# A change to a kernel

A Trainium2 kernel in Tile for eight cores. Each change is traced through the code before it is run; then its result is given, and at the end why.

## The inputs

From the reference program:

~~~python
kernel_name = 'mk_conv_seq_d2_conv_nchw96_r2_13c71b'
~~~

The reference program's inputs, by name, type and shape, before any split over the cores:

~~~text
x: bfloat16 [16, 48, 32, 32]
L0_conv_fc1_w: bfloat16 [48, 48]
L0_conv_fc1_b: bfloat16 [48]
L0_conv_fc1_s: bfloat16 [48]
L0_conv_fc1_t: bfloat16 [48]
L0_conv_ew: bfloat16 [96, 96]
L0_conv_eb: bfloat16 [96]
L0_conv_es: bfloat16 [96]
L0_conv_et: bfloat16 [96]
L0_conv_fc2_w: bfloat16 [48, 96]
L0_conv_fc2_b: bfloat16 [48]
L0_conv_fc2_s: bfloat16 [48]
L0_conv_fc2_t: bfloat16 [48]
L1_conv_w_f: bfloat16 [192, 96, 3, 3]
L1_conv_b_f: bfloat16 [192]
L1_conv_w_b: bfloat16 [192, 96, 3, 3]
L1_conv_b_b: bfloat16 [192]
L1_conv_w_proj: bfloat16 [48, 96]
L1_conv_gamma: bfloat16 [48]
L1_conv_beta: bfloat16 [48]
~~~

## The kernel

This version passes the check below.

~~~python
import numpy as np
from concourse import mybir
import concourse.bass as bass
F32 = mybir.dt.float32
BF = mybir.dt.bfloat16
U32 = mybir.dt.uint32
U16 = mybir.dt.uint16
AF = mybir.ActivationFunctionType
OP = mybir.AluOpType
AX = mybir.AxisListType
def input_shard_spec():
    return {"x": (("core_a", "core_b", "hbm"), None, None, None)}
def _consts():
    p = np.arange(128)
    eye = np.eye(128, dtype=np.float32)
    off = {}
    cols = []
    n = 0
    def put(name, a):
        nonlocal n
        off[name] = (n, n + a.shape[1])
        cols.append(a.astype(np.float32))
        n += a.shape[1]
    put("I", eye)
    put("IH", 0.5 * eye)
    put("IQ", 0.25 * eye)
    put("ONE", np.ones((128, 128)))
    i2 = (p[:, None] % 64 == np.arange(64)[None]).astype(np.float32)
    put("NEG", -64.0 * i2)
    put("I2", i2)
    put("BO", -0.5 * (p[:, None] // 64 == p[None] // 64))
    put("MK", (p[:, None] % 8 == np.arange(8)[None]).astype(np.float32))
    sel = np.zeros((128, 8, 128), np.float32)
    for q in range(128):
        sel[q, (q % 64) // 8, (q // 64) * 64:(q // 64) * 64 + 64] = 1
    put("SEL", sel.reshape(128, 1024))
    r = np.zeros((128, 2, 128), np.float32)
    r[np.arange(48), 0, np.arange(48)] = 1
    r[np.arange(48), 1, 64 + np.arange(48)] = 1
    put("R", r.reshape(128, 256))
    cb = np.concatenate(cols, 1)
    import ml_dtypes
    cb = cb.astype(ml_dtypes.bfloat16)
    cmb = ((p[:, None] % 64 == p[None] % 64) & (p[:, None] % 64 < 48)) / 16.0
    cf = np.concatenate([eye, (p % 64)[:, None], cmb], 1).astype(np.float32)
    return cb, off, cf
def kernel(tc, ins, outs):
    nc = tc.nc
    out = outs[0][:, :, :, :]
    pe, act, dve, pool, sp = nc.tensor, nc.scalar, nc.vector, nc.gpsimd, nc.sync
    cbn, off, cfn = _consts()
    cbd = nc.inline_tensor(cbn, "kcb")
    cfd = nc.inline_tensor(cfn, "kcf")
    ins = {k: v[tuple(slice(None) for _ in v.shape)] for k, v in ins.items()}
    x = ins["x"]
    with tc.tile_pool(name="c", bufs=1) as cp, tc.tile_pool(name="w", bufs=2) as wp, \
            tc.tile_pool(name="z", bufs=2, space=bass.MemoryType.PSUM) as zp, \
            tc.tile_pool(name="ps", bufs=6, space=bass.MemoryType.PSUM) as pp:
        def ps(name):
            return pp.tile([128, 512], F32, name=name, tag="w")
        x2 = cp.tile([96, 2, 32, 32], BF, name="x2")
        xs = x.rearrange("b c h w -> c b (h w)")
        for d in range(2):
            (sp if d == 0 else act).dma_start(out=x2[48 * d:48 * d + 48].rearrange("c b h w -> c b (h w)"), in_=xs)
        cb = cp.tile([128, cbn.shape[1]], BF, name="cb")
        prm = cp.tile([128, 24], BF, name="prm")
        dve.memset(prm[:], 0.0)
        fw = cp.tile([48, 48], BF, name="fw")
        sp.dma_start(out=fw[:], in_=ins["L0_conv_fc1_w"])
        col = {}
        def pcol(name, key, rows, eng, n):
            i = len(col)
            col[name] = i
            for r0 in rows:
                eng.dma_start(out=prm[r0:r0 + n, i:i + 1], in_=ins[key].unsqueeze(1))
        pcol("fs", "L0_conv_fc1_s", (0,), act, 48)
        pcol("fb", "L0_conv_fc1_b", (0,), act, 48)
        pcol("ft", "L0_conv_fc1_t", (0,), act, 48)
        sp.dma_start(out=cb[:], in_=cbd[:])
        cf = cp.tile([128, cfn.shape[1]], F32, name="cf")
        sp.dma_start(out=cf[:], in_=cfd[:])
        ewt = cp.tile([96, 96], BF, name="ewt")
        act.dma_start(out=ewt[:], in_=ins["L0_conv_ew"])
        pcol("es", "L0_conv_es", (0,), act, 96)
        pcol("eb", "L0_conv_eb", (0,), act, 96)
        pcol("et", "L0_conv_et", (0,), act, 96)
        f2w = cp.tile([48, 96], BF, name="f2w")
        sp.dma_start(out=f2w[:], in_=ins["L0_conv_fc2_w"])
        wraw = cp.tile([128, 4 * 864], BF, name="wraw")
        for d, k in enumerate(("L1_conv_w_f", "L1_conv_w_b")):
            src = ins[k].rearrange("(g o) i a b -> o g (i a b)", g=4)
            dst = wraw[:].rearrange("p (g f) -> p g f", g=4)
            pool.dma_start(out=dst[64 * d:64 * d + 48], in_=src)
        pcol("s2", "L0_conv_fc2_s", (0, 64), pool, 48)
        pcol("b2", "L0_conv_fc2_b", (0, 64), pool, 48)
        pcol("t2", "L0_conv_fc2_t", (0, 64), pool, 48)
        pcol("ga", "L1_conv_gamma", (0, 64), pool, 48)
        pcol("be", "L1_conv_beta", (0, 64), pool, 48)
        wpj = cp.tile([48, 128], BF, name="wpj")
        dve.memset(wpj[:], 0.0)
        sp.dma_start(out=wpj[:].rearrange("o (d c) -> o d c", d=2)[:, :, 0:48],
                     in_=ins["L1_conv_w_proj"].rearrange("o (d c) -> o d c", d=2))
        def C(name, rows=slice(None), shape=None):
            a, b = off[name]
            return cb[rows, a:b]
        def P(name, n=128):
            return prm[0:n, col[name]:col[name] + 1]
        I = C("I")
        IF = cf[:, 0:128]
        jcol = cf[:, 128:129]
        CMB = cf[:, 129:257]
        x1 = cp.tile([128, 32, 2, 34], BF, name="x1")
        hs = cp.tile([128, 32, 2, 34], BF, name="hs")
        WX = cp.tile([128, 3, 4, 128], BF, name="WX")
        WH = cp.tile([128, 3, 4, 128], BF, name="WH")
        BT = cp.tile([128, 2, 8, 128], BF, name="BT")
        WcT = cp.tile([96, 3, 128], BF, name="WcT")
        F = cp.tile([96, 2, 128], BF, name="F")
        PJ = cp.tile([128, 2, 128], BF, name="PJ")
        xn = cp.tile([128, 2, 8, 48], F32, name="xn")
        pool.memset(WcT[:], 0.0)
        pool.memset(BT[:], 0.0)
        pool.memset(F[:], 0.0)
        pool.memset(WX[:], 0.0)
        pool.memset(WH[:], 0.0)
        pool.memset(x1[:], 0.0)
        pool.memset(x1[32:64], 0.5)
        pool.memset(hs[:], 0.0)
        pool.memset(PJ[:], 0.0)
        weffb = cp.tile([48, 49], F32, name="weffb")
        dve.tensor_scalar(weffb[:, 0:48], fw[:], P("fs", 48), None, OP.mult)
        dve.tensor_scalar(weffb[:, 48:49], P("fb", 48), P("fs", 48), P("ft", 48), OP.mult, OP.add)
        whm = cp.tile([48, 96], BF, name="whm")
        dve.tensor_copy(whm[:, 0:48], weffb[:, 0:48])
        dve.tensor_tensor(whm[:, 48:96], weffb[:, 0:48], whm[:, 0:48], OP.subtract)
        db = cp.tile([48, 48], F32, name="db")
        dgb = cp.tile([48, 2, 48], BF, name="dgb")
        dve.tensor_scalar(db[:], IF[0:48, 0:48], weffb[:, 48:49], None, OP.mult)
        dve.tensor_copy(dgb[:, 0], db[:])
        dve.tensor_tensor(dgb[:, 1], db[:], dgb[:, 0], OP.subtract)
        pw = ps("pw")
        pe.matmul(pw[0:96, 0:48], lhsT=whm[:], rhs=I[0:48, 0:48], start=True, stop=True)
        W1T = cp.tile([96, 48], BF, name="W1T")
        act.copy(W1T[:], pw[0:96, 0:48])
        x2v = x2[:].rearrange("c b (wr r) (wc k) -> c b wr r wc k", wr=4, wc=4)
        WR = [(0, 3), (1, 2)]
        xw = cp.tile([96, 2, 8, 2, 64], BF, name="xw")
        for hf in range(2):
            for w in range(2):
                for b in range(2):
                    o_ = xw[:, hf, 4 * b:4 * b + 4, w, :].rearrange("p q (r k) -> p r q k", r=8)
                    i_ = x2v[:, b, WR[hf][w]]
                    if hf == 1:
                        pool.tensor_copy(o_, i_)
                    elif w == 0:
                        dve.tensor_copy(o_, i_)
                    else:
                        act.copy(o_, i_)
        def pair_ap(hf, p):
            return xw[:, hf, p].rearrange("p w n -> p (w n)")
        ss = cp.tile([128, 16], F32, name="ss")
        nods = []
        for hf in range(2):
            nd = ps("nd")
            ndv = nd[:, 0:384].rearrange("p (q c) -> p q c", q=8)
            for j in range(2):
                pe.matmul(ndv, lhsT=C("ONE")[0:48], rhs=dgb[:, j].unsqueeze(1).to_broadcast([48, 8, 48]),
                          start=(j == 0), stop=False, skip_group_check=True)
            for p in range(8):
                pe.matmul(ndv[:, p], lhsT=pair_ap(hf, p), rhs=W1T[:], start=False, stop=True, skip_group_check=True)
            sq = wp.tile([128, 384], F32, name="sq")
            act.activation(sq[:], nd[:, 0:384], AF.Square)
            dve.tensor_reduce(ss[:, hf * 8:hf * 8 + 8], sq[:].rearrange("p (q c) -> p q c", q=8), AX.X, OP.add)
            nods.append(ndv)
        mx = cp.tile([128, 16], F32, name="mx")
        rn = cp.tile([128, 16], F32, name="rn")
        sqv = cp.tile([128, 16], F32, name="sqv")
        dve.tensor_scalar(mx[:], ss[:], 1e-24, None, OP.max)
        act.activation(mx[:], mx[:], AF.Sqrt)
        dve.reciprocal(rn[:], mx[:])
        dve.tensor_scalar(sqv[:], ss[:], 1e24, 1.0, OP.mult, OP.min)
        Gs = []
        for hf in range(2):
            dve.tensor_tensor(xn[:, hf], nods[hf], rn[:, hf * 8:hf * 8 + 8].unsqueeze(2).to_broadcast([128, 8, 48]), OP.mult)
            Dq = wp.tile([128, 8, 64], BF, name="Dq")
            pool.tensor_tensor(Dq[:], C("I2").unsqueeze(1).to_broadcast([128, 8, 64]),
                               sqv[:, hf * 8:hf * 8 + 8].unsqueeze(2).to_broadcast([128, 8, 64]), OP.mult)
            pt = ps("pt")
            ptv = pt[:].rearrange("p (q n) -> p q n", q=8)
            for p in range(8):
                for w in range(2):
                    r = slice(64 * w, 64 * w + 64)
                    pe.matmul(ptv[64 * w:64 * w + 48, p], lhsT=xn[r, hf, p, :], rhs=IF[r, r], start=True, stop=True)
            xnT = wp.tile([128, 8, 64], F32, name="xnT")
            for w in range(2):
                r = slice(64 * w, 64 * w + 48)
                (act.copy if w == 0 else dve.tensor_copy)(xnT[r], ptv[r])
            G = ps("G")
            Gv = G[:].rearrange("p (q m) -> p q m", q=8)
            pe.matmul(Gv, lhsT=I, rhs=C("NEG").unsqueeze(1).to_broadcast([128, 8, 64]), start=True, stop=False, skip_group_check=True)
            pe.matmul(Gv, lhsT=C("BO"), rhs=Dq[:], start=False, stop=False, skip_group_check=True)
            for p in range(8):
                for w in range(2):
                    a = xnT[64 * w:64 * w + 48, p]
                    pe.matmul(Gv[64 * w:64 * w + 64, p], lhsT=a, rhs=a, start=False, stop=True, skip_group_check=True)
            Gs.append(Gv)
        esb = cp.tile([96, 1], F32, name="esb")
        dve.tensor_scalar(esb[:], P("eb", 96), P("es", 96), P("et", 96), OP.mult, OP.add)
        pe1 = ps("pe1")
        for j in range(2):
            pe.matmul(pe1[0:48, j * 96:j * 96 + 96], lhsT=ewt[:, 48 * j:48 * j + 48], rhs=I[0:96, 0:96], start=True, stop=True)
        eT = cp.tile([48, 3, 96], F32, name="eT")
        act.copy(eT[:, 2], pe1[0:48, 0:96])
        act.copy(eT[:, 1], pe1[0:48, 96:192])
        dve.tensor_tensor(eT[:, 0], eT[:, 2], eT[:, 1], OP.subtract)
        pe2 = ps("pe2")
        for j in range(3):
            pe.matmul(pe2[0:96, 49 * j:49 * j + 49], lhsT=eT[:, j], rhs=weffb[:], start=True, stop=True)
        wc = cp.tile([96, 3, 49], F32, name="wc")
        dve.tensor_scalar(wc[:].rearrange("p a b -> p (a b)"), pe2[0:96, 0:147], P("es", 96), None, OP.mult)
        whl = cp.tile([96, 3, 96], BF, name="whl")
        dve.tensor_copy(whl[:, :, 0:48], wc[:, :, 0:48])
        dve.tensor_tensor(whl[:, :, 48:96], wc[:, :, 0:48], whl[:, :, 0:48], OP.subtract)
        bA = cp.tile([96, 1], F32, name="bA")
        dve.tensor_tensor(bA[:], wc[:, 2, 48:49], esb[:], OP.add)
        pe3 = ps("pe3")
        for j in range(3):
            pe.matmul(pe3[0:96, 96 * j:96 * j + 96], lhsT=whl[:, j], rhs=I[0:96, 0:96], start=True, stop=True)
        act.copy(WcT[:, :, 0:96], pe3[0:96, 0:288].rearrange("p (a b) -> p a b", a=3))
        f2s = cp.tile([48, 96], BF, name="f2s")
        dve.tensor_scalar(f2s[:], f2w[:], P("s2", 48), None, OP.mult)
        be2 = cp.tile([112, 1], F32, name="be2")
        dve.tensor_scalar(be2[:], P("b2", 112), P("s2", 112), P("t2", 112), OP.mult, OP.add)
        pf = ps("pf")
        pe.matmul(pf[0:96, 0:48], lhsT=f2s[:], rhs=I[0:48, 0:48], start=True, stop=True)
        act.copy(F[:, 0, 0:48], pf[0:96, 0:48])
        act.copy(F[:, 1, 64:112], pf[0:96, 0:48])
        pj = ps("pj")
        pe.matmul(pj[:, 0:48], lhsT=wpj[:], rhs=C("IH")[0:48, 0:48], start=True, stop=True)
        act.copy(PJ[0:48, 0, 0:48], pj[0:48, 0:48])
        act.copy(PJ[64:112, 0, 64:112], pj[64:112, 0:48])
        act.copy(PJ[0:48, 1, 64:112], pj[0:48, 0:48])
        act.copy(PJ[64:112, 1, 0:48], pj[64:112, 0:48])
        def l0_half(hf):
            Gv = Gs[hf]
            v8 = wp.tile([128, 8, 8], F32, name="v8")
            i8 = wp.tile([128, 8, 8], U32, name="i8")
            for p in range(8):
                dve.max(v8[:, p], Gv[:, p])
            for p in range(8):
                dve.max_index(i8[:, p], v8[:, p], Gv[:, p])
            ib = wp.tile([128, 64], BF, name="ib")
            dve.tensor_copy(ib[:], i8[:].rearrange("p a b -> p (a b)"))
            pi = ps("pi")
            for w in range(2):
                r = slice(64 * w, 64 * w + 64)
                pe.matmul(pi[r, 0:64], lhsT=ib[r, :], rhs=I[r, r], start=True, stop=True)
            D = wp.tile([128, 8, 64], BF, name="D")
            dve.tensor_tensor(D[:], pi[:, 0:64].unsqueeze(1).to_broadcast([128, 8, 64]),
                              C("MK").unsqueeze(2).to_broadcast([128, 8, 64]), OP.mult)
            for q in range(2):
                pb = ps("pbt")
                for p in range(4):
                    pe.matmul(pb[:, p * 96:p * 96 + 96], lhsT=pair_ap(hf, 4 * q + p), rhs=WcT[:, 1, 0:96], start=True, stop=True)
                act.copy(BT[:, hf, 4 * q:4 * q + 4, 0:96], pb[:, 0:384].rearrange("p (a b) -> p a b", a=4))
            gs = wp.tile([96, 2, 512], BF, name="gs")
            for w in range(2):
                pself = ps("pself")
                for b in range(2):
                    pe.matmul(pself[:, 256 * b:256 * b + 256], lhsT=WcT[:, 2], rhs=x2v[:, b, WR[hf][w]].rearrange("c r w k -> c (r w k)"), start=True, stop=True)
                act.activation(gs[:, w], pself[0:96, :], AF.Gelu, bias=bA[:])
            hm = wp.tile([96, 2, 2, 8, 32], BF, name="hm")
            for p in range(8):
                b, wc_ = divmod(p, 4)
                pb = ps("pbc")
                pe.matmul(pb[:], lhsT=C("SEL")[:, 128 * p:128 * p + 128], rhs=D[:].rearrange("p a b -> p (a b)"), start=True, stop=True)
                OH = wp.tile([128, 512], BF, name="OH")
                dve.tensor_scalar(OH[:], pb[:], jcol, None, OP.is_equal)
                gl = wp.tile([96, 2, 512], BF, name="gl")
                for w in range(2):
                    r = slice(64 * w, 64 * w + 64)
                    pg = ps("pg")
                    pe.matmul(pg[:].rearrange("p (k n) -> p k n", k=8), lhsT=WcT[:, 0],
                              rhs=xw[:, hf, p, w].unsqueeze(1).to_broadcast([96, 8, 64]),
                              start=True, stop=False, skip_group_check=True)
                    pe.matmul(pg[:], lhsT=BT[r, hf, p], rhs=OH[r, :], start=False, stop=True, skip_group_check=True)
                    act.activation(gl[:, w], pg[0:96, :], AF.Gelu, bias=bA[:])
                t1 = wp.tile([96, 2, 256], BF, name="t1")
                dve.tensor_tensor(t1[:], gl[:, :, 0:256], gl[:, :, 256:512], OP.max)
                t2 = wp.tile([96, 2, 128], BF, name="t2")
                dve.tensor_tensor(t2[:], t1[:, :, 0:128], t1[:, :, 128:256], OP.max)
                for w in range(2):
                    dve.tensor_tensor(hm[:, w, b, :, 8 * wc_:8 * wc_ + 8],
                                      t2[:, w, 0:64].rearrange("p (r c) -> p r c", r=8),
                                      t2[:, w, 64:128].rearrange("p (r c) -> p r c", r=8), OP.max)
            hmf = hm[:].rearrange("p w b r k -> p w (b r k)")
            dve.tensor_tensor(hmf, hmf, gs[:], OP.max)
            for sw in range(2):
                po = ps("po")
                for k in range(2):
                    w = k ^ sw
                    pe.matmul(po[:], lhsT=F[:, k], rhs=hmf[:, w], start=(k == 0), stop=False, skip_group_check=True)
                for k in range(2):
                    w = k ^ sw
                    for b in range(2):
                        pe.matmul(po[:, 256 * b:256 * b + 256], lhsT=C("R")[0:48, 128 * k:128 * k + 128],
                                  rhs=x2v[0:48, b, WR[hf][w]].rearrange("c r w k -> c (r w k)"), start=False, stop=(k == 1), skip_group_check=True)
                for k in range(2):
                    wr = WR[hf][k ^ sw]
                    rows = slice(64 * k, 64 * k + 48)
                    src = po[rows, :].rearrange("p (b r w) -> p r b w", b=2, r=8)
                    if k == 0:
                        dst = x1[rows, 8 * wr:8 * wr + 8, :, 1:33]
                    else:
                        s0 = 31 - 8 * wr
                        dst = x1[rows, s0 - 7:s0 + 1, :, 1:33][:, ::-1]
                    for b in range(2):
                        if k == 0:
                            act.activation(dst[:, :, b], src[:, :, b], AF.Identity, bias=be2[rows])
                        else:
                            dve.tensor_scalar(dst[:, :, b], src[:, :, b], be2[rows], None, OP.add)
        l0_half(0)
        for d, k in enumerate(("L1_conv_b_f", "L1_conv_b_b")):
            bsrc = ins[k].rearrange("(u g o) -> u g o", u=1, g=4)
            sp.dma_start(out=WX[48:49, 1, :, 64 * d:64 * d + 48], in_=bsrc)
            sp.dma_start(out=WX[49:50, 1, 2, 64 * d:64 * d + 48], in_=bsrc[:, 2])
        GORD = [0, 1, 2, 3]
        for xh, Wd in ((0, WX), (1, WH)):
            for kw in range(3):
                pl = ps("pl")
                for g in range(4):
                    o0 = g * 864 + xh * 432
                    sc = ("IH" if g != 2 else "I") if xh == 0 else ("IQ" if g != 2 else "IH")
                    for d in range(2):
                        r = slice(64 * d, 64 * d + 48)
                        src = wraw[r, o0:o0 + 432].rearrange("p (i k) -> p i k", k=9)[:, :, 3 + kw]
                        pe.matmul(pl[r, g * 48:g * 48 + 48], lhsT=src, rhs=C(sc)[r, 64 * d:64 * d + 48], start=True, stop=True)
                plv = pl[:, 0:192].rearrange("p (g o) -> p g o", g=4)
                act.copy(Wd[0:48, kw, :, 0:48], plv[0:48])
                dve.tensor_copy(Wd[64:112, kw, :, 64:112], plv[64:112])
        l0_half(1)
        ysb = cp.tile([128, 2, 16, 32], BF, name="ysb")
        pool.memset(ysb[96:128], 0.0)
        st6 = cp.tile([112, 4, 6], F32, name="st6")
        T = wp.tile([112, 4, 64], F32, name="T")
        dve.memset(T[:], 0.0)
        z = None
        yp = None
        for t in range(32):
            if t % 2 == 0:
                z = zp.tile([128, 2, 4, 64], F32, name="z")
                for g in range(4):
                    for kw in (1, 0, 2):
                        pe.matmul(z[:, :, g].rearrange("p s (b w) -> p s b w", b=2), lhsT=WX[0:112, kw, g], rhs=x1[0:112, t:t + 2, :, kw:kw + 32],
                                  start=(kw == 1 and g == 0), stop=False, skip_group_check=True)
            zt = z[:, t % 2]
            if t > 0:
                for g in range(4):
                    for kw in range(3):
                        pe.matmul(zt[:, g].rearrange("p (b w) -> p b w", b=2), lhsT=WH[0:112, kw, g], rhs=hs[0:112, t - 1, :, kw:kw + 32],
                                  start=False, stop=(kw == 2), skip_group_check=True)
            og = wp.tile([112, 64], F32, name="og")
            act.activation(T[:, 0:3], zt[0:112, 0:3], AF.Tanh)
            act.activation(og[:], zt[0:112, 3], AF.Tanh)
            uv = wp.tile([112, 2, 64], F32, name="uv")
            dve.scalar_tensor_tensor(uv[:], T[:, 0:2], 1.0, T[:, 2:4], OP.add, OP.mult)
            Tn = wp.tile([112, 4, 64], F32, name="T")
            dve.scalar_tensor_tensor(Tn[:, 3], uv[:, 1], 0.5, uv[:, 0], OP.mult, OP.add)
            th = wp.tile([112, 64], F32, name="th")
            act.activation(th[:], Tn[:, 3], AF.Tanh, scale=0.5)
            dve.scalar_tensor_tensor(hs[0:112, t, :, 1:33], og[:].rearrange("p (b w) -> p b w", b=2), 1.0,
                                     th[:].rearrange("p (b w) -> p b w", b=2), OP.add, OP.mult)
            T = Tn
            if t >= 16:
                s = t - 16
                if s % 4 == 0:
                    yp = ps("yp")
                yv = yp[:, 64 * (s % 4):64 * (s % 4) + 64].rearrange("p (b w) -> p b w", b=2)
                pe.matmul(yv, lhsT=PJ[0:112, 0], rhs=hs[0:112, t, :, 1:33], start=True, stop=False, skip_group_check=True)
                pe.matmul(yv, lhsT=PJ[0:112, 1], rhs=hs[0:112, 31 - t, :, 1:33], start=False, stop=True, skip_group_check=True)
                if s % 4 == 3:
                    dve.bn_stats(st6[:, s // 4], yp[0:112, 0:256])
                    act.copy(ysb[0:112, :, s - 3:s + 1, :].rearrange("p b s w -> p s b w"),
                             yp[0:112, 0:256].rearrange("p (s b w) -> p s b w", s=4, b=2))
        mv = cp.tile([112, 2], F32, name="mv")
        dve.bn_aggr(mv[:], st6[:])
        msq = cp.tile([112, 1], F32, name="msq")
        dve.tensor_tensor(msq[:], mv[:, 0:1], mv[:, 0:1], OP.mult)
        snd = cp.tile([128, 2], F32, name="snd")
        dve.memset(snd[:], 0.0)
        dve.tensor_copy(snd[0:112, 0:1], mv[:, 0:1])
        dve.tensor_tensor(snd[0:112, 1:2], mv[:, 1:2], msq[:], OP.add)
        xg = cp.tile([128, 2, 16, 32], BF, name="xg")
        dve.memset(xg[:], 0.0)
        for b in range(2):
            pool.tensor_copy(xg[0:112, b], x1[0:112, 16:32, b, 1:33])
        ally = cp.tile([128, 8, 1024], BF, name="ally")
        allx = cp.tile([128, 8, 1024], BF, name="allx")
        alls = cp.tile([128, 8, 2], F32, name="alls")
        with tc.collective(replica_groups=[list(range(8))], shared_outs=[ally[:], allx[:], alls[:]], sems=3) as cc:
            inc0 = cc.remote_dma_broadcast_einops(allx[:], xg[:].rearrange("p b s w -> p (b s w)"), remote_sem=cc.sems[0], repeat="R p f -> S p R f")
            inc1 = cc.remote_dma_broadcast_einops(ally[:], ysb[:].rearrange("p b s w -> p (b s w)"), remote_sem=cc.sems[1], repeat="R p f -> S p R f")
            inc2 = cc.remote_dma_broadcast_einops(alls[:], snd[:], remote_sem=cc.sems[2], repeat="R p f -> S p R f")
            cc.wait_inc(cc.sems[0], 16, acquire=[allx[:]])
            cc.wait_inc(cc.sems[1], 16, acquire=[ally[:]])
            cc.wait_inc(cc.sems[2], 16, acquire=[alls[:]])
        ssum = cp.tile([128, 2], F32, name="ssum")
        dve.tensor_reduce(ssum[:], alls[:].rearrange("p r f -> p f r"), AX.X, OP.add)
        pst = ps("pst")
        pe.matmul(pst[:, 0:2], lhsT=CMB, rhs=ssum[:], start=True, stop=True)
        gst = cp.tile([128, 2], F32, name="gst")
        dve.tensor_copy(gst[:], pst[:, 0:2])
        va = cp.tile([128, 4], F32, name="va")
        dve.tensor_tensor(va[:, 0:1], gst[:, 0:1], gst[:, 0:1], OP.mult)
        dve.tensor_tensor(va[:, 1:2], gst[:, 1:2], va[:, 0:1], OP.subtract)
        dve.tensor_scalar(va[:, 1:2], va[:, 1:2], 1e-5, None, OP.add)
        mh = cp.tile([128, 1], F32, name="mh")
        dve.memset(mh[:], -0.5)
        pool.tensor_tensor(va[:, 2:3], va[:, 1:2], mh[:], OP.pow)
        sb = cp.tile([128, 2], F32, name="sb")
        dve.tensor_tensor(sb[:, 0:1], va[:, 2:3], P("ga"), OP.mult)
        dve.tensor_tensor(va[:, 3:4], sb[:, 0:1], gst[:, 0:1], OP.mult)
        dve.tensor_tensor(sb[:, 1:2], P("be"), va[:, 3:4], OP.subtract)
        ov = out.rearrange("(r b) c h w -> c r b (h w)", r=8)
        for r in range(8):
            yr = wp.tile([112, 1024], BF, name="yr")
            act.activation(yr[:], ally[0:112, r], AF.Relu, scale=sb[0:112, 0:1], bias=sb[0:112, 1:2])
            fr = wp.tile([112, 2, 16, 32], BF, name="fr")
            dve.tensor_tensor(fr[0:48].rearrange("p b s w -> p (b s w)"), yr[0:48], allx[0:48, r], OP.add)
            for b in range(2):
                a0 = yr[64:112, 512 * b:512 * b + 512].rearrange("p (s w) -> p s w", s=16)
                a1 = allx[64:112, r, 512 * b:512 * b + 512].rearrange("p (s w) -> p s w", s=16)
                dve.tensor_tensor(fr[64:112, b][:, ::-1], a0, a1, OP.add)
            sp.dma_start(out=ov[:, r, :, 512:1024], in_=fr[0:48].rearrange("p b s w -> p b (s w)"))
            act.dma_start(out=ov[:, r, :, 0:512], in_=fr[64:112].rearrange("p b s w -> p b (s w)"))
~~~

## The check

Each version is built for the chip and then run in the instruction-level simulator with its race detector on. The run must end, and the outputs must be finite and agree with the reference within bounds. A version can fail by a data race, a semaphore race, a deadlock, NaN or inf, wrong values, a read of memory that it has not written, or a refusal by the build. The simulator fills memory that was never written with NaN and refuses most reads of bytes that still belong to an earlier tile. Tile gives a tile its slot at its first write; tiles of one tag take their slots in the order in which the code first writes them, while other ready work may be reordered; a deadlock over slots is found when the kernel is built.

## Change 1, to the kernel above

~~~diff
--- before.py
+++ after.py
@@ -33,6 +33,7 @@
     sel = np.zeros((128, 8, 128), np.float32)
     for q in range(128):
         sel[q, (q % 64) // 8, (q // 64) * 64:(q // 64) * 64 + 64] = 1
+    nA = n
     put("SEL", sel.reshape(128, 1024))
     r = np.zeros((128, 2, 128), np.float32)
     r[np.arange(48), 0, np.arange(48)] = 1
@@ -43,68 +44,69 @@
     cb = cb.astype(ml_dtypes.bfloat16)
     cmb = ((p[:, None] % 64 == p[None] % 64) & (p[:, None] % 64 < 48)) / 16.0
     cf = np.concatenate([eye, (p % 64)[:, None], cmb], 1).astype(np.float32)
-    return cb, off, cf
+    return cb, off, cf, nA
 def kernel(tc, ins, outs):
     nc = tc.nc
     out = outs[0][:, :, :, :]
     pe, act, dve, pool, sp = nc.tensor, nc.scalar, nc.vector, nc.gpsimd, nc.sync
-    cbn, off, cfn = _consts()
+    cbn, off, cfn, nA = _consts()
     cbd = nc.inline_tensor(cbn, "kcb")
     cfd = nc.inline_tensor(cfn, "kcf")
     ins = {k: v[tuple(slice(None) for _ in v.shape)] for k, v in ins.items()}
     x = ins["x"]
     with tc.tile_pool(name="c", bufs=1) as cp, tc.tile_pool(name="w", bufs=2) as wp, \
             tc.tile_pool(name="z", bufs=2, space=bass.MemoryType.PSUM) as zp, \
-            tc.tile_pool(name="ps", bufs=6, space=bass.MemoryType.PSUM) as pp:
+            tc.tile_pool(name="pw", bufs=1, space=bass.MemoryType.PSUM) as pw_pool, \
+            tc.tile_pool(name="ps", bufs=3, space=bass.MemoryType.PSUM) as pp:
         def ps(name):
             return pp.tile([128, 512], F32, name=name, tag="w")
+        act.preload_act_table_set("sqrt_and_others")
         x2 = cp.tile([96, 2, 32, 32], BF, name="x2")
         xs = x.rearrange("b c h w -> c b (h w)")
-        for d in range(2):
-            (sp if d == 0 else act).dma_start(out=x2[48 * d:48 * d + 48].rearrange("c b h w -> c b (h w)"), in_=xs)
+        sp.dma_start(out=x2[0:48].rearrange("c b h w -> c b (h w)"), in_=xs)
+        act.dma_start(out=x2[48:96].rearrange("c b h w -> c b (h w)"), in_=xs)
         cb = cp.tile([128, cbn.shape[1]], BF, name="cb")
-        prm = cp.tile([128, 24], BF, name="prm")
-        dve.memset(prm[:], 0.0)
         fw = cp.tile([48, 48], BF, name="fw")
+        cf = cp.tile([128, cfn.shape[1]], F32, name="cf")
+        prm = {}
+        def pcol(name, key, rows, eng, n):
+            t_ = cp.tile([128, 1], BF, name="prm_" + name)
+            prm[name] = t_
+            for r0 in rows:
+                eng.dma_start(out=t_[r0:r0 + n], in_=ins[key].unsqueeze(1))
         sp.dma_start(out=fw[:], in_=ins["L0_conv_fc1_w"])
-        col = {}
-        def pcol(name, key, rows, eng, n):
-            i = len(col)
-            col[name] = i
-            for r0 in rows:
-                eng.dma_start(out=prm[r0:r0 + n, i:i + 1], in_=ins[key].unsqueeze(1))
         pcol("fs", "L0_conv_fc1_s", (0,), act, 48)
-        pcol("fb", "L0_conv_fc1_b", (0,), act, 48)
-        pcol("ft", "L0_conv_fc1_t", (0,), act, 48)
-        sp.dma_start(out=cb[:], in_=cbd[:])
-        cf = cp.tile([128, cfn.shape[1]], F32, name="cf")
+        pcol("fb", "L0_conv_fc1_b", (0,), sp, 48)
+        pcol("ft", "L0_conv_fc1_t", (0,), sp, 48)
+        sp.dma_start(out=cb[:, 0:nA], in_=cbd[:, 0:nA])
         sp.dma_start(out=cf[:], in_=cfd[:])
         ewt = cp.tile([96, 96], BF, name="ewt")
-        act.dma_start(out=ewt[:], in_=ins["L0_conv_ew"])
-        pcol("es", "L0_conv_es", (0,), act, 96)
-        pcol("eb", "L0_conv_eb", (0,), act, 96)
-        pcol("et", "L0_conv_et", (0,), act, 96)
+        pool.dma_start(out=ewt[:], in_=ins["L0_conv_ew"])
+        pcol("es", "L0_conv_es", (0,), pool, 96)
+        pcol("eb", "L0_conv_eb", (0,), pool, 96)
+        pcol("et", "L0_conv_et", (0,), pool, 96)
+        sp.dma_start(out=cb[:, nA:], in_=cbd[:, nA:])
         f2w = cp.tile([48, 96], BF, name="f2w")
         sp.dma_start(out=f2w[:], in_=ins["L0_conv_fc2_w"])
         wraw = cp.tile([128, 4 * 864], BF, name="wraw")
         for d, k in enumerate(("L1_conv_w_f", "L1_conv_w_b")):
             src = ins[k].rearrange("(g o) i a b -> o g (i a b)", g=4)
             dst = wraw[:].rearrange("p (g f) -> p g f", g=4)
-            pool.dma_start(out=dst[64 * d:64 * d + 48], in_=src)
-        pcol("s2", "L0_conv_fc2_s", (0, 64), pool, 48)
-        pcol("b2", "L0_conv_fc2_b", (0, 64), pool, 48)
-        pcol("t2", "L0_conv_fc2_t", (0, 64), pool, 48)
-        pcol("ga", "L1_conv_gamma", (0, 64), pool, 48)
-        pcol("be", "L1_conv_beta", (0, 64), pool, 48)
+            sp.dma_start(out=dst[64 * d:64 * d + 48], in_=src)
+        pcol("s2", "L0_conv_fc2_s", (0, 64), sp, 48)
+        pcol("b2", "L0_conv_fc2_b", (0, 64), sp, 48)
+        pcol("t2", "L0_conv_fc2_t", (0, 64), sp, 48)
         wpj = cp.tile([48, 128], BF, name="wpj")
         dve.memset(wpj[:], 0.0)
         sp.dma_start(out=wpj[:].rearrange("o (d c) -> o d c", d=2)[:, :, 0:48],
                      in_=ins["L1_conv_w_proj"].rearrange("o (d c) -> o d c", d=2))
+        pcol("ga", "L1_conv_gamma", (0, 64), sp, 48)
+        pcol("be", "L1_conv_beta", (0, 64), sp, 48)
         def C(name, rows=slice(None), shape=None):
             a, b = off[name]
             return cb[rows, a:b]
         def P(name, n=128):
-            return prm[0:n, col[name]:col[name] + 1]
+            return prm[name][0:n]
         I = C("I")
         IF = cf[:, 0:128]
         jcol = cf[:, 128:129]
@@ -114,18 +116,23 @@
         WX = cp.tile([128, 3, 4, 128], BF, name="WX")
         WH = cp.tile([128, 3, 4, 128], BF, name="WH")
         BT = cp.tile([128, 2, 8, 128], BF, name="BT")
-        WcT = cp.tile([96, 3, 128], BF, name="WcT")
+        WcT = cp.tile([98, 3, 128], BF, name="WcT")
+        xw = cp.tile([98, 2, 8, 2, 64], BF, name="xw")
         F = cp.tile([96, 2, 128], BF, name="F")
         PJ = cp.tile([128, 2, 128], BF, name="PJ")
         xn = cp.tile([128, 2, 8, 48], F32, name="xn")
+        for nm in ("s2", "b2", "t2"):
+            dve.memset(prm[nm][32:64], 0.0)
         pool.memset(WcT[:], 0.0)
-        pool.memset(BT[:], 0.0)
+        pool.memset(xw[96:98], 1.0)
+        pool.memset(BT[:, :, :, 96:128], 0.0)
         pool.memset(F[:], 0.0)
+        pool.memset(x1[32:64], 0.5)
+        for t_ in (x1, hs):
+            v_ = t_[:].rearrange("p s b w -> p (s b) w")
+            pool.memset(v_[0:128, :, 0:34:33], 0.0)
         pool.memset(WX[:], 0.0)
         pool.memset(WH[:], 0.0)
-        pool.memset(x1[:], 0.0)
-        pool.memset(x1[32:64], 0.5)
-        pool.memset(hs[:], 0.0)
         pool.memset(PJ[:], 0.0)
         weffb = cp.tile([48, 49], F32, name="weffb")
         dve.tensor_scalar(weffb[:, 0:48], fw[:], P("fs", 48), None, OP.mult)
@@ -144,11 +151,10 @@
         act.copy(W1T[:], pw[0:96, 0:48])
         x2v = x2[:].rearrange("c b (wr r) (wc k) -> c b wr r wc k", wr=4, wc=4)
         WR = [(0, 3), (1, 2)]
-        xw = cp.tile([96, 2, 8, 2, 64], BF, name="xw")
         for hf in range(2):
             for w in range(2):
                 for b in range(2):
-                    o_ = xw[:, hf, 4 * b:4 * b + 4, w, :].rearrange("p q (r k) -> p r q k", r=8)
+                    o_ = xw[0:96, hf, 4 * b:4 * b + 4, w, :].rearrange("p q (r k) -> p r q k", r=8)
                     i_ = x2v[:, b, WR[hf][w]]
                     if hf == 1:
                         pool.tensor_copy(o_, i_)
@@ -157,7 +163,7 @@
                     else:
                         act.copy(o_, i_)
         def pair_ap(hf, p):
-            return xw[:, hf, p].rearrange("p w n -> p (w n)")
+            return xw[0:96, hf, p].rearrange("p w n -> p (w n)")
         ss = cp.tile([128, 16], F32, name="ss")
         nods = []
         for hf in range(2):
@@ -218,15 +224,19 @@
             pe.matmul(pe2[0:96, 49 * j:49 * j + 49], lhsT=eT[:, j], rhs=weffb[:], start=True, stop=True)
         wc = cp.tile([96, 3, 49], F32, name="wc")
         dve.tensor_scalar(wc[:].rearrange("p a b -> p (a b)"), pe2[0:96, 0:147], P("es", 96), None, OP.mult)
-        whl = cp.tile([96, 3, 96], BF, name="whl")
+        whl = cp.tile([96, 3, 98], BF, name="whl")
+        dve.memset(whl[:, 1, 96:98], 0.0)
         dve.tensor_copy(whl[:, :, 0:48], wc[:, :, 0:48])
         dve.tensor_tensor(whl[:, :, 48:96], wc[:, :, 0:48], whl[:, :, 0:48], OP.subtract)
         bA = cp.tile([96, 1], F32, name="bA")
         dve.tensor_tensor(bA[:], wc[:, 2, 48:49], esb[:], OP.add)
+        for j in (0, 2):
+            dve.tensor_copy(whl[:, j, 96:97], bA[:])
+            dve.tensor_tensor(whl[:, j, 97:98], bA[:], whl[:, j, 96:97], OP.subtract)
         pe3 = ps("pe3")
         for j in range(3):
-            pe.matmul(pe3[0:96, 96 * j:96 * j + 96], lhsT=whl[:, j], rhs=I[0:96, 0:96], start=True, stop=True)
-        act.copy(WcT[:, :, 0:96], pe3[0:96, 0:288].rearrange("p (a b) -> p a b", a=3))
+            pe.matmul(pe3[0:98, 96 * j:96 * j + 96], lhsT=whl[:, j], rhs=I[0:96, 0:96], start=True, stop=True)
+        act.copy(WcT[:, :, 0:96], pe3[0:98, 0:288].rearrange("p (a b) -> p a b", a=3))
         f2s = cp.tile([48, 96], BF, name="f2s")
         dve.tensor_scalar(f2s[:], f2w[:], P("s2", 48), None, OP.mult)
         be2 = cp.tile([112, 1], F32, name="be2")
@@ -261,14 +271,15 @@
             for q in range(2):
                 pb = ps("pbt")
                 for p in range(4):
-                    pe.matmul(pb[:, p * 96:p * 96 + 96], lhsT=pair_ap(hf, 4 * q + p), rhs=WcT[:, 1, 0:96], start=True, stop=True)
+                    pe.matmul(pb[:, p * 96:p * 96 + 96], lhsT=pair_ap(hf, 4 * q + p), rhs=WcT[0:96, 1, 0:96], start=True, stop=True)
                 act.copy(BT[:, hf, 4 * q:4 * q + 4, 0:96], pb[:, 0:384].rearrange("p (a b) -> p a b", a=4))
             gs = wp.tile([96, 2, 512], BF, name="gs")
             for w in range(2):
                 pself = ps("pself")
                 for b in range(2):
-                    pe.matmul(pself[:, 256 * b:256 * b + 256], lhsT=WcT[:, 2], rhs=x2v[:, b, WR[hf][w]].rearrange("c r w k -> c (r w k)"), start=True, stop=True)
-                act.activation(gs[:, w], pself[0:96, :], AF.Gelu, bias=bA[:])
+                    pe.matmul(pself[:, 256 * b:256 * b + 256].rearrange("p (r q k) -> p r q k", r=8, q=4), lhsT=WcT[:, 2],
+                              rhs=xw[:, hf, 4 * b:4 * b + 4, w].rearrange("p q (r k) -> p r q k", r=8), start=(b == 0), stop=True, skip_group_check=True)
+                act.activation(gs[:, w], pself[0:96, :], AF.Gelu)
             hm = wp.tile([96, 2, 2, 8, 32], BF, name="hm")
             for p in range(8):
                 b, wc_ = divmod(p, 4)
@@ -281,10 +292,10 @@
                     r = slice(64 * w, 64 * w + 64)
                     pg = ps("pg")
                     pe.matmul(pg[:].rearrange("p (k n) -> p k n", k=8), lhsT=WcT[:, 0],
-                              rhs=xw[:, hf, p, w].unsqueeze(1).to_broadcast([96, 8, 64]),
+                              rhs=xw[:, hf, p, w].unsqueeze(1).to_broadcast([98, 8, 64]),
                               start=True, stop=False, skip_group_check=True)
                     pe.matmul(pg[:], lhsT=BT[r, hf, p], rhs=OH[r, :], start=False, stop=True, skip_group_check=True)
-                    act.activation(gl[:, w], pg[0:96, :], AF.Gelu, bias=bA[:])
+                    act.activation(gl[:, w], pg[0:96, :], AF.Gelu)
                 t1 = wp.tile([96, 2, 256], BF, name="t1")
                 dve.tensor_tensor(t1[:], gl[:, :, 0:256], gl[:, :, 256:512], OP.max)
                 t2 = wp.tile([96, 2, 128], BF, name="t2")
@@ -338,39 +349,50 @@
                 plv = pl[:, 0:192].rearrange("p (g o) -> p g o", g=4)
                 act.copy(Wd[0:48, kw, :, 0:48], plv[0:48])
                 dve.tensor_copy(Wd[64:112, kw, :, 64:112], plv[64:112])
-        l0_half(1)
         ysb = cp.tile([128, 2, 16, 32], BF, name="ysb")
         pool.memset(ysb[96:128], 0.0)
         st6 = cp.tile([112, 4, 6], F32, name="st6")
-        T = wp.tile([112, 4, 64], F32, name="T")
-        dve.memset(T[:], 0.0)
-        z = None
+        Cc = wp.tile([112, 64], F32, name="Cc")
+        dve.memset(Cc[:], 0.0)
         yp = None
+        zb = [None, None]
+        BW = "p (b w) -> p b w"
+        GSRC = {"f": (0, 0), "o": (0, 1), "i": (1, 0), "g": (1, 1)}
+        GW = {"i": 0, "f": 1, "g": 2, "o": 3}
+        warm = pw_pool.tile([128, 512], F32, name="warm")
         for t in range(32):
-            if t % 2 == 0:
-                z = zp.tile([128, 2, 4, 64], F32, name="z")
-                for g in range(4):
+            if t == 8:
+                l0_half(1)
+            if t % 4 == 0:
+                zb = [zp.tile([128, 4, 2, 64], F32, name="zfo"), zp.tile([128, 4, 2, 64], F32, name="zig")]
+                for gi, g in enumerate("fgio"):
+                    bk, ix = GSRC[g]
                     for kw in (1, 0, 2):
-                        pe.matmul(z[:, :, g].rearrange("p s (b w) -> p s b w", b=2), lhsT=WX[0:112, kw, g], rhs=x1[0:112, t:t + 2, :, kw:kw + 32],
-                                  start=(kw == 1 and g == 0), stop=False, skip_group_check=True)
-            zt = z[:, t % 2]
+                        pe.matmul(zb[bk][:, :, ix].rearrange("p s (b w) -> p s b w", b=2), lhsT=WX[0:112, kw, GW[g]],
+                                  rhs=x1[0:112, t:t + 4, :, kw:kw + 32], start=(kw == 1 and gi < 2), stop=False, skip_group_check=True)
+            zt = [zb[0][:, t % 4], zb[1][:, t % 4]]
             if t > 0:
-                for g in range(4):
+                for g in "figo":
+                    bk, ix = GSRC[g]
                     for kw in range(3):
-                        pe.matmul(zt[:, g].rearrange("p (b w) -> p b w", b=2), lhsT=WH[0:112, kw, g], rhs=hs[0:112, t - 1, :, kw:kw + 32],
+                        pe.matmul(zt[bk][:, ix].rearrange(BW, b=2), lhsT=WH[0:112, kw, GW[g]], rhs=hs[0:112, t - 1, :, kw:kw + 32],
                                   start=False, stop=(kw == 2), skip_group_check=True)
+            pe.matmul(warm[:, 0:256], lhsT=I, rhs=cb[:, 0:256], start=True, stop=True)
+            tf = wp.tile([112, 64], F32, name="tf")
+            tig = wp.tile([112, 2, 64], F32, name="tig")
             og = wp.tile([112, 64], F32, name="og")
-            act.activation(T[:, 0:3], zt[0:112, 0:3], AF.Tanh)
-            act.activation(og[:], zt[0:112, 3], AF.Tanh)
-            uv = wp.tile([112, 2, 64], F32, name="uv")
-            dve.scalar_tensor_tensor(uv[:], T[:, 0:2], 1.0, T[:, 2:4], OP.add, OP.mult)
-            Tn = wp.tile([112, 4, 64], F32, name="T")
-            dve.scalar_tensor_tensor(Tn[:, 3], uv[:, 1], 0.5, uv[:, 0], OP.mult, OP.add)
+            act.activation(tf[:], zt[0][0:112, 0], AF.Tanh)
+            act.activation(tig[:], zt[1][0:112], AF.Tanh)
+            act.activation(og[:], zt[0][0:112, 1], AF.Tanh)
+            vv = wp.tile([112, 64], F32, name="vv")
+            uu = wp.tile([112, 64], F32, name="uu")
+            dve.scalar_tensor_tensor(vv[:], tf[:], 1.0, Cc[:], OP.add, OP.mult)
+            dve.scalar_tensor_tensor(uu[:], tig[:, 0], 1.0, tig[:, 1], OP.add, OP.mult)
+            Cc = wp.tile([112, 64], F32, name="Cc")
+            dve.scalar_tensor_tensor(Cc[:], vv[:], 0.5, uu[:], OP.mult, OP.add)
             th = wp.tile([112, 64], F32, name="th")
-            act.activation(th[:], Tn[:, 3], AF.Tanh, scale=0.5)
-            dve.scalar_tensor_tensor(hs[0:112, t, :, 1:33], og[:].rearrange("p (b w) -> p b w", b=2), 1.0,
-                                     th[:].rearrange("p (b w) -> p b w", b=2), OP.add, OP.mult)
-            T = Tn
+            act.activation(th[:], Cc[:], AF.Tanh, scale=0.5)
+            dve.scalar_tensor_tensor(hs[0:112, t, :, 1:33], og[:].rearrange(BW, b=2), 1.0, th[:].rearrange(BW, b=2), OP.add, OP.mult)
             if t >= 16:
                 s = t - 16
                 if s % 4 == 0:
~~~

### Trace

1. Hunks in order.
 - `_consts` returns `nA`, the column of `cb` where SEL begins.
 - PSUM pools become z (bufs 2, tags zfo and zig), pw (1 bank) and ps (3 banks).
 - An activation table preload is added.
 - `prm` changes from one zeroed [128, 24] tile to one [128, 1] tile per parameter. Loads move between queues, and `cb` loads in two parts.
 - Three DVE memsets of `prm[nm][32:64]` are added. The memsets of x1, hs and BT are narrowed.
 - WcT and xw grow to 98 rows, and `whl` to 98 columns, to carry the Gelu bias.
 - pself and pg contract over 98 rows.
 - The recurrence uses two banks per 4 steps, with `l0_half(1)` at t == 8, a warm matmul and separate gate tiles.

2. PSUM space. A z tile is 4·2·64·4 = 2048 bytes, one bank. Two tags times two buffers give 4 banks, plus 1 for pw and 3 for ps, so 8 of 8 are used and the pools fit.

3. Can three ps slots deadlock? pw, nd0 and nd1 fill the pool.
 - `act.copy(W1T...)` frees pw, which lets pt in. xn[:,0] frees nd0 for G0. xn[:,1] frees nd1, and G1 follows.
 - With G0 and G1 held, pe1, pe2, pe3, pf and pj pass one at a time through the third slot, since each has its evacuation before the next first write.
 - In `l0_half(0)`, G0 is freed by `max_index`, which needs only G0. G1 stays held until t = 8, leaving two slots for pbc, pg, po and pl.
 - pbc needs only D, and pg needs OH, made from pbc, so no two held tiles wait on each other. yp starts at t = 16, after G1 is gone. Slots come from a free set, so a held G1 does not block the others, and with these dependences no cycle forms.

4. Is x1 ready for the early steps? `l0_half(0)` has WR (0, 3).
 - Its forward rows are 0–7 and 24–31. Its backward rows for wr = 3 (s0 = 7) are 0–7, and for wr = 0 (s0 = 31) are 24–31.
 - The reads `x1[0:112, t:t + 4]` at t = 0 and 4 cover rows 0–7. At t = 8, `l0_half(1)` precedes the read of rows 8–11. At t = 28, rows 28–31 are already written.
 - Partitions 48–63 hold 0.5 from `pool.memset(x1[32:64], 0.5)`, and columns 0 and 33 are zero everywhere. The bias rows 48 and 49 of WX are nonzero only at kw = 1, which reads columns 1–32. The narrowing holds.

5. hs. Step t writes all of `hs[0:112, t, :, 1:33]`, including 48–63, where z is zero. Edge columns are zeroed. Reads at t - 1 and 31 - t (15 down to 0) find written bytes. BT columns 0–95 come from `act.copy`, and 96–127 from the memset.

6. Recurrence groups.
 - The order "fgio" gives start to f (bank 0) and g (bank 1), since gi < 2. The Trainium skill's PSUM page says such a start clears the written bits of the whole bank, and later non-start writes overwrite where the bit is clear. i and o therefore overwrite first, and then accumulate.
 - GW i = 0, f = 1, g = 2, o = 3 agrees with the old `(T0+1)*T2` and `(T1+1)*T3`. At t = 0 Cc is zero from its memset, and the two Cc slots alternate. The warm matmul writes its own bank only.

7. Bias folding. xw rows 96–97 are 1.0, written by a memset starting at partition 96. whl columns 96 and 97 hold the high and residual halves of bA for j = 0 and 2, and zero for j = 1. pe3 has M = 98, and WcT takes 98 rows. The self term equals the old bias. pself starts only at b = 0, and b = 1 lands on clear bits. This is consistent.

8. Who writes the parameter tiles now? fs, fb and ft are read at 48 rows, and es, eb and et at 96; all of those are loaded. `be2` reads b2, s2 and t2 at 112 rows: 0–47 and 64–111 are loaded, and 48–63 come from `dve.memset(prm[nm][32:64], 0.0)`.

9. Does that memset touch loaded rows? It covers partitions 32–63, while `pcol("s2", ..., (0, 64), sp, 48)` loads 0–47 and stands earlier in the code.
 - Tile keeps a write-after-write in code order, so the memset waits for the DMA and zeroes rows 32–47 of s2, b2 and t2. In the old code the memset came before the loads.
 - `f2s` rows 32–47 become 0, so F has no fc2 weights for output channels 32–47 in either direction. `be2[32:48]` is 0 in the forward direction.
 - x1 for those channels is then only the residual, without its bias on the forward side. The outputs stay finite but differ. This is a certain value error.

10. ga and be: are they covered at every read? Their tiles are loaded at 0–47 and 64–111 only, and the memset loop names only s2, b2 and t2. The old `dve.memset(prm[:], 0.0)` covered the rest and is gone.
 - Near the end, `dve.tensor_tensor(sb[:, 0:1], va[:, 2:3], P("ga"), OP.mult)` uses the default n = 128, so it reads `prm["ga"][0:128]`, with partitions 48–63 and 112–127 never written. `P("be")` repeats this.
 - Could NaN reach the output? `yr` rows 48–63 take it through the scale, but fr uses only rows 0–47 and 64–111. The outputs themselves stay finite. The read of unwritten bytes takes place all the same, and no other line writes those partitions.

11. Remaining places. The `cb` halves together cover every column. DMAs from the sync, activation and pool queues into SBUF are legal. The growth in SBUF is a few small tiles. The Trainium skill does not say how the table preload call behaves, so nothing rests on it.

12. Weighing. Two faults are certain on every schedule. Zeroed rows 32–47 spoil x1 early, but would be noticed only when outputs are compared. The read of unwritten ga rows comes during the run, before any comparison, and the simulator holds NaN in those bytes. The forecast is that the run fails on the read of never-written memory at `P("ga")`. Wrong values are the next most likely report, if that read is tolerated because its lanes are discarded, and an intermediate NaN in sb is another form the report could take.

Verdict before the run: it reads memory that it has not written, or goes out of bounds (chance of passing: 3 in 100).

### Result

The version read memory that it had not written, or went out of bounds.

~~~text
concourse.bass_interp.WorkerFailure: Worker process crashed during simulation: 1 (exit code 1), 2 (exit code 1), 3 (exit code 1), 4 (exit code 1), 5 (exit code 1), 6 (exit code 1), 7 (exit code 1)
Worker 1 raised RuntimeError: Attempt to read data for sbuf tensor prm_ga_151 (id: 23) accessed memory that's partially uninitialized
(The other workers' errors are in this exception's `raised`, and on stderr.)
~~~

## Trying a fix

Step 10 found it: prm_ga_151 is the tile prm["ga"], loaded at 0–47 and 64–111 but read whole by P("ga"); prm["be"] repeats it. Step 9's late memset spoils s2, b2, t2. Zeroing each two-range tile inside pcol, before its loads, supplies both coverage and order.

~~~diff
--- before.py
+++ after.py
@@ -73,4 +73,6 @@
             t_ = cp.tile([128, 1], BF, name="prm_" + name)
             prm[name] = t_
+            if len(rows) > 1:
+                dve.memset(t_[:], 0.0)
             for r0 in rows:
                 eng.dma_start(out=t_[r0:r0 + n], in_=ins[key].unsqueeze(1))
@@ -122,6 +124,4 @@
         PJ = cp.tile([128, 2, 128], BF, name="PJ")
         xn = cp.tile([128, 2, 8, 48], F32, name="xn")
-        for nm in ("s2", "b2", "t2"):
-            dve.memset(prm[nm][32:64], 0.0)
         pool.memset(WcT[:], 0.0)
         pool.memset(xw[96:98], 1.0)
~~~

All five tiles with two row ranges are zeroed on 128 partitions first, and the loads follow in code order, so no read meets unwritten bytes and rows 32–47 keep their parameters. No tile or PSUM bank is added. The remaining risk is a fault hidden behind the stop: a value slip in the 98-row bias or the four-step gate banks, or a race. The trace of both holds, which favours a pass. Chance of passing: 89 in 100.

The patched version passed the check.

The run confirms that the two edits together bring the kernel through the check; neither edit was tested alone, and the patched version was not run on a chip. The patch cures both faults and keeps the split into one tile per parameter. The ten loads of s2, b2, t2, ga and be now wait for their tile's zero fill. The code shows no other place to mend.

## Why change 1 failed

Two rules decide the case. The check states the first: a version can fail by a read of memory that it has not written. In the kernel before the change, `dve.memset(prm[:], 0.0)` zeroed the one shared tile ahead of every load and so covered each gap between the row ranges.

For the read of ga the code settles the chip: the undefined `sb` rows stay in their lanes. `yr` takes rows 0–111, and `fr` uses only 0–47 and 64–111. Only the checker objects, and for it the memset is a formality.

The second rule is that Tile keeps overlapping writes in code order, so a fill that stands after a load erases what was loaded. The line `dve.memset(prm[nm][32:64], 0.0)` stands after the loads and so erases rows 32–47, which would have given wrong values on a chip too. No run showed this by itself, since the failing run stopped at ga before any comparison. Before the change the zero fill stood ahead of these loads, so it erased nothing.

The trace in hindsight. The forecast was right. Step 10 decided it, and its unwritten ranges recount correctly. Step 12's doubt, whether the read would be tolerated because its lanes are discarded, is settled: it is refused. The fault of step 9 holds by the code but was never reported alone, since the simulation stopped at ga; the patched version does not have it, its memset being issued before the loads. Step 11 left the table preload open; the patched version keeps that call unchanged and passes.

To carry over. When one zero-filled parameter tile is split into a tile per parameter, list for each new tile the partitions its loads write and the partitions each read takes (here a default of 128), and check that any filling memset stands before the loads it overlaps.
